# A change to a kernel

A Trainium2 kernel in raw Bass. Each change is traced through the code before it is run; then its result is given, and at the end why.

## The inputs

The reference program's inputs, by name, type and shape:

~~~text
L0_attn_x: float32 [2, 2048, 256]
L0_attn_Wq: float32 [256, 512]
L0_attn_Wk: float32 [256, 512]
L0_attn_Wv: float32 [256, 256]
L0_attn_Wg: float32 [256, 256]
L0_attn_Wgk1: float32 [256, 16]
L0_attn_Wgk2: float32 [16, 512]
L0_attn_bgk2: float32 [512]
L0_attn_Wo: float32 [256, 256]
L0_attn_gnw: float32 [64]
L0_ffn_Win: float32 [256, 64]
L0_ffn_bin_: float32 [64]
L0_ffn_W1: float32 [64, 16]
L0_ffn_b1: float32 [64, 16]
L0_ffn_W2: float32 [64, 16]
L0_ffn_b2: float32 [64]
L0_ffn_Wout: float32 [64, 256]
L0_ffn_bout: float32 [256]
L0_c: float32 [2, 256]
L0_wmod: float32 [256, 1536]
L1_attn_in_proj_w: float32 [1024, 256]
L1_attn_conv_w: float32 [512, 1, 4]
L1_attn_conv_b: float32 [512]
L1_attn_x_proj_w: float32 [96, 512]
L1_attn_dt_head_w: float32 [512, 64]
L1_attn_dt_head_b: float32 [512]
L1_attn_out_proj_w: float32 [256, 512]
L1_attn_D: float32 [512]
L1_ffn_gate_w: float32 [8, 256]
L1_ffn_w1: float32 [8, 256, 1024]
L1_ffn_w2: float32 [8, 1024, 256]
L1_c: float32 [2, 256]
L1_wmod: float32 [256, 1536]
~~~

## The kernel

This version passes the check below. Parts that the changes do not touch are left out, as marked.

~~~python
from collections import namedtuple
from contextlib import ExitStack
import itertools
import numpy as np
import concourse.bass as bass
from concourse import mybir
F32 = mybir.dt.float32
BF16 = mybir.dt.bfloat16
U32 = mybir.dt.uint32
I32 = mybir.dt.int32
F32R = mybir.dt.float32r
ALU = mybir.AluOpType
ACT = mybir.ActivationFunctionType
AX_X = mybir.AxisListType.X
P = 128
B, T, D = 2, 2048, 256
DC = D // P
TB = 256
NB = B * T // TB
BPB = T // TB
NT = TB // P
H, DK, DV, LR = 4, 128, 64, 16
# ... lines 23 to 27 left out
DI, DS, DR, DCV = 512, 16, 64, 4
# ... lines 29 to 31 left out
NL = B * E
TT = T // P
LB = E * TT
LT = B * LB
# ... lines 36 to 38 left out
LOOKS = BITS // 2
# ... lines 40 to 47 left out
STEPS = 64
AT = dict(
    stat_a=0, ln_a=2, rows_a=4, turn_a=6, mod_a=7, low=8, v=17, lr=14, v_s=17, z=21, abs=21, exl=23, gk=27, G0=27,
    G1=28, eG0=25, eG1=27, ends=28, q0=31, k0=33, queries0=36, keys0=36, sc0=39, kgt0=38,
    scored0=42, kv0=42, q1=44, queries1=45, states0=51, k1=48, keys1=51, sc1=54, kgt1=54, scored1=53, kv1=55, g=58,
# ... lines 53 to 55 left out
    xs0=45, xs1=46, inz0=50, sz0=46, dkq_mm=50, dkq=52, inz1=51, sz1=52, kturn=53, kk=53, dt0=53, dt1=55, sig0=54,
# ... lines 57 to 59 left out
PER_BLOCK = dict(
# ... lines 61 to 63 left out
    v_mm=1, v_s=2, g_mm=1, sg=1, q_mm=2, k_mm=2, qg=2, kin=2, kgt_mm=2, kgt=2, att_mm0=1, att_mm1=1, att=2, kv_mm=2,
    state=NCH * H, o_mm=1, o_sq=1, ms_mm=1, ms_ln=1, rms=1, o_n=1, og=1, wo_mm=1,
    win_mm=1, ffn_s=1, relu=FJ, facc=FJ, wout_mm=1,
    halo=1, in_x=2, x_cp=6, tail=1, conv=(DCV - 1) * DT, xs=2, in_z=2, sz=2, dkq_mm=1, dkq=1, kq_out=16,
# ... lines 68 to 70 left out
PER_BLOCK.update({f"ln{n}_{what}": 1 for n in "abcd" for what in ("rows",)})
# ... lines 72 to 109 left out
FOLD_SIZES = [("c0", DC * B), ("c1", DC * B), ("wo", DC * D), ("wout2", D), ("bout", D), ("outproj", DT * D)]
CONST_AT, CONST_W = layout(CONST_SIZES)
# ... lines 112 to 121 left out
SEL_AT, SEL_W = layout([(name, n) for name, n, _ in SEL_TILES])
EARLY_CONSTS = SEL_AT["prob"][0]
NEAR = 2 * TT
BANK_AT, _ = layout([("sums", P), ("bitsu", 3 * LOOKS), ("step", 1), ("one", 1), ("red", TT), ("a", P), ("b", P)])
class Selection:
    def __init__(self, nc, sem, home, scores, ones_s, ident_s):
        self.nc, self.sem, self.scores, self.ones_s, self.ident_s = nc, sem, scores, ones_s, ident_s
# ... lines 129 to 133 left out
        views = {name: tile(name, dt) for name, _, dt in SEL_TILES}
# ... lines 135 to 156 left out
    def pe_step(self, pe, b, n, bank):
        sem, cnt = self.sem, self.cnt
        pe.wait_ge(sem("selected"), b * SUMS + n)
        if n == 1:
            last = pe.transpose(bank[:, 0:P], self.pl[:, b * LB:(b + 1) * LB], self.ident_s)
# ... lines 162 to 168 left out
        else:
            last = pe.transpose(bank[:, 0:P], self.run, self.ident_s)
        last.then_inc(sem("sel_sums"), 1)
    def dve_step(self, dve, b, n, bank):
        sem, seg, thr, cand, cnt = self.sem, self.seg, self.thr, self.cand, self.cnt
# ... lines 174 to 183 left out
        def look(i):
            do(dve.tensor_tensor(cand, thr.broadcast_to([P, 3]), bitsu[:, i * 3:i * 3 + 3], ALU.bitwise_or))
            for j in range(3):
                last = dve.tensor_scalar(self.hit[:, j, :], seg, cand[:, j:j + 1].bitcast(F32), 0.0, ALU.is_ge,
                                         ALU.add, accum_out=cnt[:, j:j + 1])
            last.then_inc(sem("selected"), 1)
        def settle(i):
            do(dve.tensor_scalar(self.passed, bank[:, 0:3], float(K), self.bitsf[:, i * 3:i * 3 + 1], ALU.is_ge, ALU.mult))
# ... lines 192 to 263 left out
    def place(self, dve, k, bank=None):
# ... lines 265 to 303 left out
def build(nc, x_in, consts, weights, folds, wmod0, wmod1, w1_d, w2_d, out):
    xn_d = nc.dram_tensor("xn_rows", (B * T, D), F32, kind="Internal").ap()
    x_rows = x_in.rearrange("b t d -> (b t) d")
    out_rows = out.rearrange("b t d -> (b t) d")
    with ExitStack() as top:
# ... lines 309 to 311 left out
        def sem(name):
            if name not in names:
                names[name] = top.enter_context(nc.semaphore(name))
            return names[name]
        scores = keep("scores", [P, B * TT * E])
        fixed = keep("fixed", [P, FIXED_W])
        ident_s, ones_s = (fixed[:, CONST_AT[n][0]:CONST_AT[n][0] + P] for n in ("ident", "ones"))
        col1 = keep("col1", [P, 6 * DC * B])
        gb1 = keep("gb1", [P, B * D])
# ... lines 321 to 323 left out
        select = Selection(nc, sem, W, scores, ones_s, ident_s)
        w_ds = (("w1_in", w1_d), ("w2_in", w2_d))
        with nc.Block() as block:
            last = layers(nc, block, sem, x_rows, consts, weights, folds, wmod0, wmod1, out_rows, xn_d,
                          scores, fixed, ones_s, ident_s, col1, gb1, W, w_in, xg, select, w_ds)
            experts(nc, block, sem, select, last, w_ds, w_in, xg, out_rows, xn_d, ident_s, col1, gb1)
LastTurns = namedtuple("LastTurns", "sp pe act dve pool")
def layers(nc, block, sem, x_rows, consts, weights, folds, wmod0, wmod1, out_rows, xn_d,
           scores, fixed, ones_s, ident_s, col1, gb1, W, w_in, xg, select, w_ds):
    with ExitStack() as ctx:
# ... lines 334 to 346 left out
        wo_g = sb("wo_g", [P, B, DC, D])
        wout_g = sb("wout_g", [P, B, D])
        bout_g = sb("bout_g", [3 * 32, B, 2, D], BF16)
# ... lines 350 to 352 left out
        oproj_g = sb("oproj_g", [P, B, DT, D])
        dskip = sb("dskip", [P, DT, P])
        col0 = sb("col0", [P, 6 * DC * B])
# ... lines 356 to 361 left out
        def modcol(col, what, c, b):
            return col[:, bass.ds((what * DC + c) * B + b, 1)]
# ... lines 364 to 380 left out
        kgt = xg[:, 1].rearrange("p s d -> p (s d)").rearrange("p (t h n) -> p t h n", t=NT, h=H)
        att = sb("att", [P, NT, H, CH])
        S = sb("S", [P, 2 + NCH, H * DV])
# ... lines 384 to 393 left out
        dkq = sb("dkq", [P, TB])
# ... lines 395 to 401 left out
        EARLY = [("wmod", 2 * DC * 6 * D), ("fold", FOLD_W), ("silr", 2 * B * DC * P), ("gabs", 4 * B * D), ("gsig", 4 * B * D),
                 ("gmul", 3 * B * D), ("wo_n", DC * D), ("bg", B * D)]
# ... lines 404 to 415 left out
        silr = part(early_at, "silr").rearrange("p (l b c n) -> p l b c n", l=2, b=B, c=DC)
        gabs, gsig = (part(early_at, name).rearrange("p (g n) -> p g n", g=4) for name in ("gabs", "gsig"))
        gmul = part(early_at, "gmul").rearrange("p (g n) -> p g n", g=3)
        bg = part(early_at, "bg").rearrange("p (b n) -> p b n", b=B)
        silc = sb("silc", [P, 2, DC * B])
        bpart = sb("bpart", [P, B, D], BF16)
# ... lines 422 to 432 left out
        pD = [ps(f"pD{i}", [P, 512]) for i in range(2)]
        pY = ps("pY", [P, NT, DI])
# ... lines 435 to 443 left out
        def x_at(it, t, n=1):
            return xt[:, bass.ds((it % XBUF) * (NT * D) + t * D, n * D)]
        def turn2(buf, it, n, at=0, size=None):
# ... lines 447 to 475 left out
        def turn(pe, it, n, rows, bank):
            pe.wait_ge(sem(f"ln{n}_rows"), it + 1)
            for c in range(DC):
                for t in range(NT):
                    i = pe.transpose(bank[:, c * TB + t * P:c * TB + (t + 1) * P], rows[:, t, c * P:(c + 1) * P],
                                     ident_s[:, :])
# ... lines 482 to 490 left out
        def attn_pe(pe, it, n):
            def scores_of(hp):
                pe.wait_ge(sem("kin"), it * 2 + hp + 1)
                for t in range(NT):
                    for h2 in range(2):
                        i = pe.transpose(pA[1 - hp][:, (t * 2 + h2) * P:(t * 2 + h2 + 1) * P],
                                         kin[:, 2 * hp + h2, t * P:(t + 1) * P], ident_s[:, :])
# ... lines 498 to 504 left out
            def added_of(hp):
                pe.wait_ge(sem("kgt"), it * 2 + hp + 1)
                for t in range(NT):
                    for h2 in range(2):
                        h = 2 * hp + h2
                        i = pe.matmul(pA[1 - hp][:, :].rearrange("p (c h n) -> p c h n", h=2, n=DV)[:, 2 * t:2 * t + 2, h2, :],
                                      kgt[:, t, h, :], vh[:, t, :, h * DV:(h + 1) * DV], start=True, stop=True)
                i.then_inc(sem("kv_mm"), 1)
            def summed_over(bank, hp):
                for h2 in range(2):
                    h = 2 * hp + h2
                    for t in range(NT):
                        i = pe.matmul(bank[:, h2 * TB + t * P:h2 * TB + (t + 1) * P],
                                      lz[:, (t * H + h) * DK:(t * H + h + 1) * DK], upto_s[:, :], start=True, stop=True)
                i.then_inc(sem("cum_mm"), 1)
            if n == AT["turn_a"]:
                after(pe, "x_attn", it)
                turn(pe, it, "a", xnA, pA[0])
            if n == AT["low"]:
                after(pe, "og", it)
                if it == 1:
                    pe.wait_ge(sem("weights_in"), 16)
                pe.wait_ge(sem("hT_a"), (it + 1) * DC)
                for c in range(DC):
                    for t in range(NT):
                        i = pe.matmul(pA[1][t * LRQ:t * LRQ + LR, 0:P], wgk1[:, c, :], hA[:, c, t * P:(t + 1) * P],
                                      start=(c == 0), stop=(c == DC - 1), skip_group_check=True)
                i.then_inc(sem("low_rank"), 1)
            if n == AT["v"]:
                pe.wait_ge(sem("hT_a"), (it + 1) * DC)
                for t in range(NT):
                    for c in range(DC):
                        i = pe.matmul(pA[0][:, t * D:(t + 1) * D], hA[:, c, t * P:(t + 1) * P], wv[:, c, :],
                                      start=(c == 0), stop=(c == DC - 1))
                i.then_inc(sem("v_mm"), 1)
            if n == AT["z"]:
                pe.wait_ge(sem("lr"), it + 1)
                pe.wait_ge(sem("v_s"), it * 2 + 1)
                for t in range(NT):
                    rows = slice(t * LRQ, t * LRQ + LR + 1)
                    pe.matmul(pA[t][:, :], lr[rows, :], wgk2[rows, :], start=True, stop=True)\
                        .then_inc(sem("z"), 1)
            if n == AT["G0"]:
                pe.wait_ge(sem("gk"), it + 1)
                summed_over(pA[1], 0)
            if n == AT["G1"]:
                summed_over(pA[0], 1)
            if n == AT["q0"]:
                pe.wait_ge(sem("eG"), it * 2 + 1)
                project(pe, wq, pA[1], 0, "q_mm")
            if n == AT["k0"]:
                pe.wait_ge(sem("eG"), it * 2 + 2)
                project(pe, wk, pA[0], 0, "k_mm")
            if n == AT["sc0"]:
                scores_of(0)
            if n == AT["kv0"]:
                added_of(0)
            if n == AT["q1"]:
                pe.wait_ge(sem("att"), it * 2 + 1)
                project(pe, wq, pA[0], 1, "q_mm")
# ... lines 565 to 571 stand in the diff
            if n == AT["g"]:
                pe.wait_ge(sem("att"), it * 2 + 2)
                for m in range(DC):
                    for c in range(DC):
                        i = pe.matmul(pA[1][:, m * TB:(m + 1) * TB], wg[:, c, m * P:(m + 1) * P], hA[:, c, :],
                                      start=(c == 0), stop=(c == DC - 1))
                i.then_inc(sem("g_mm"), 1)
            if n == AT["o"]:
                pe.wait_ge(sem("state"), it * 16 + 16)
                def o_of(hp, c, h2):
                    return pA[0][h2 * DV:(h2 + 1) * DV, hp * TB + c * CH:hp * TB + (c + 1) * CH]
                for hp in range(2):
                    for c in range(NCH):
                        for h2 in range(2):
                            h = 2 * hp + h2
                            pe.matmul(o_of(hp, c, h2), S[:, 1 + c, h * DV:(h + 1) * DV], qg[:, h, c * CH:(c + 1) * CH],
                                      start=True, stop=False, skip_group_check=True)
                        for h2 in range(2):
                            h = 2 * hp + h2
                            i = pe.matmul(o_of(hp, c, h2), vh[:, c // 2, c % 2, h * DV:(h + 1) * DV], att[:, c // 2, h, :],
                                          start=False, stop=True, skip_group_check=True)
                i.then_inc(sem("o_mm"), 1)
            if n == AT["ms"]:
                pe.wait_ge(sem("sg"), it + 1)
                pe.wait_ge(sem("o_sq"), it + 1)
                pe.matmul(pA[1][:, :], headones[:, :], o_q, start=True, stop=True).then_inc(sem("ms_mm"), 1)
            if n == AT["wo"]:
                if it == 1:
                    pe.wait_ge(sem("folded"), 2)
                pe.wait_ge(sem("og"), it + 1)
                wof = wo_g[:, :, :, :].rearrange("p b c n -> p (b c n)")
                for t in range(NT):
                    for c in range(DC):
                        i = pe.matmul(pA[0][:, t * D:(t + 1) * D], og[:, c * TB + t * P:c * TB + (t + 1) * P],
                                      wof[:, bass.ds((batch(it) * DC + c) * D, D)],
                                      start=(c == 0), stop=(c == DC - 1))
                i.then_inc(sem("wo_mm"), 1)
        def project(pe, wt, bank, hp, done):
            for h2 in range(2):
                h = 2 * hp + h2
                for c in range(DC):
                    i = pe.matmul(bank[:, h2 * TB:(h2 + 1) * TB], wt[:, c, h * DK:(h + 1) * DK], hA[:, c, :],
                                  start=(c == 0), stop=(c == DC - 1))
            i.then_inc(sem(done), 1)
        def attn_act(act, it, n):
            def turned(hp):
                act.wait_ge(sem("kgt_mm"), it * 2 + hp + 1)
                act.activation(kgt[:, :, 2 * hp:2 * hp + 2, :],
                               pA[1 - hp][:, :].rearrange("p (t h n) -> p t h n", t=NT, h=2), ACT.Copy, scale=KV_SCALE)\
                    .then_inc(sem("kgt"), 1)
            def two(x, hp):
                return flat(x[:, 2 * hp:2 * hp + 2, :])
            def decays(hp):
                act.wait_ge(sem("cum_mm"), it * 2 + hp + 1)
                act.activation(two(qg, hp), pA[1 - hp][:, :], ACT.Exp, scale=1.0 / GN)
                act.activation(two(kin, hp), pA[1 - hp][:, :], ACT.Exp, scale=-1.0 / GN).then_inc(sem("eG"), 1)
            if n == AT["ln_a"]:
                ln_scale(act, it, "a")
            if n == AT["rows_a"]:
                after(act, "turn_a", it)
                ln_rows(act, it, "a", lambda t: x_at(it, t), xnA)
            if n == AT["mod_a"]:
                after(act, "g_mm", it)
                modulate(act, it, "a", pA[0], col0, 1, 0, hA)
            if n == AT["lr"]:
                act.wait_ge(sem("low_rank"), it + 1)
                for t in range(NT):
                    rows = slice(t * LRQ, t * LRQ + LR)
                    i = act.activation(lr[rows, :], pA[1][rows, 0:P], ACT.Copy)
                i.then_inc(sem("lr"), 1)
            if n == AT["v_s"]:
                act.wait_ge(sem("v_mm"), it + 1)
                after(act, "o_mm", it)
                for half in range(2):
                    r = slice(half * CH, (half + 1) * CH)
                    i = act.activation(vh[r, :, half, :], pA[0][r, :].rearrange("p (t n) -> p t n", t=NT), ACT.Copy)
                i.then_inc(sem("v_s"), 1)
            if n == AT["abs"]:
                after(act, "og", it)
                for t in range(NT):
                    act.wait_ge(sem("z"), it * 2 + t + 1)
                    act.activation(lz[:, t * H * DK:(t + 1) * H * DK], pA[t][:, :], ACT.Abs).then_inc(sem("z_read"), 1)
            if n == AT["exl"]:
                act.wait_ge(sem("z_read"), it * 2 + 2)
                act.activation(lz[:, :], lz[:, :], ACT.Exp, scale=-1.0).then_inc(sem("z_exp"), 1)
                act.wait_ge(sem("z_exp"), it + 1)
                act.activation(lz[:, :], lz[:, :], ACT.Ln, bias=ones_s[:, 0:1]).then_inc(sem("z_ln"), 1)
            if n == AT["S0"]:
                settled(act)
                act.wait_ge(sem("state"), it * 16)
                after(act, "o_mm", it)
                act.activation(S[:, 1, :], flat(S[:, :, :])[:, bass.ds(later(it) * ((1 + NCH) * H * DV), H * DV)], ACT.Copy)\
                    .then_inc(sem("v_s"), 1)
# ... lines 665 to 671 stand in the diff
                act.activation(glast[:, :, :], qg[:, :, :].rearrange("p h (c t) -> p h c t", t=CH)[:, :, :, CH - 1],
                               ACT.Copy, scale=1.0 / KV_SCALE).then_inc(sem("glast"), 1)
            if n == AT["sg"]:
                act.wait_ge(sem("g_mm"), it + 1)
                act.activation(sg[:, :], pA[1][:, :], ACT.Silu).then_inc(sem("sg"), 1)
            if n == AT["o_sq"]:
                act.wait_ge(sem("o_mm"), it + 1)
                act.activation(o_q, pA[0][:, :], ACT.Square).then_inc(sem("o_sq"), 1)
            if n == AT["rms"]:
                act.preload_act_table_set("natural_log_exp_and_others")
                act.wait_ge(sem("ms_mm"), it + 1)
                act.activation(pA[1][:, :], pA[1][:, :], ACT.Ln, bias=epst[:, :], scale=1.0 / DV).then_inc(sem("ms_ln"), 1)
                act.wait_ge(sem("ms_ln"), it + 1)
                act.activation(pA[1][:, :], pA[1][:, :], ACT.Exp, scale=-0.5).then_inc(sem("rms"), 1)
        def attn_dve(dve, it, n):
            def pair(x, hp):
                return x[:, 2 * hp:2 * hp + 2, :].rearrange("p h t -> p (h t)")
            def queries(hp):
                dve.wait_ge(sem("q_mm"), it * 2 + hp + 1)
                dve.scalar_tensor_tensor(pair(qg, hp), pA[1 - hp][:, :], DK ** -0.5, pair(qg, hp), ALU.mult, ALU.mult)\
                    .then_inc(sem("qg"), 1)
            def keys(hp):
                dve.wait_ge(sem("k_mm"), it * 2 + hp + 1)
                dve.tensor_tensor(pair(kin, hp), pA[0][:, :], pair(kin, hp), ALU.mult).then_inc(sem("kin"), 1)
            def states(hp):
                if hp == 0:
                    dve.wait_ge(sem("v_s"), it * 2 + 2)
                dve.wait_ge(sem("kv_mm"), it * 2 + hp + 1)
                two = slice(2 * hp * DV, 2 * (hp + 1) * DV)
                for c in range(NCH):
                    added = pA[1 - hp][:, c * 2 * DV:(c + 1) * 2 * DV]
                    if c > 0:
                        dve.wait_ge(sem("state"), it * 16 + hp * 8 + 2 * c)
                    dve.scalar_tensor_tensor(added, S[:, 1 + c, two], KV_SCALE, added, ALU.mult, ALU.add)\
                        .then_inc(sem("state"), 1)
                    dve.wait_ge(sem("state"), it * 16 + hp * 8 + 2 * c + 1)
                    dve.tensor_tensor(S[:, 2 + c, two].rearrange("p (h n) -> p h n", h=2),
                                      added.rearrange("p (h n) -> p h n", h=2),
                                      glast[:, 2 * hp:2 * hp + 2, c].unsqueeze(2).broadcast_to([P, 2, DV]), ALU.mult)\
                        .then_inc(sem("state"), 1)
            def scored(hp):
                settled(dve)
                dve.wait_ge(sem(f"att_mm{hp}"), it + 1)
                dve.copy_predicated(att[:, :, 2 * hp:2 * hp + 2, :],
                                    causal[:, :].rearrange("p (t h n) -> p t h n", t=NT, h=2),
                                    pA[hp][:, 0:2 * NT * CH].rearrange("p (t h n) -> p t h n", t=NT, h=2))\
                    .then_inc(sem("att"), 1)
            if n == AT["stat_a"]:
                settled(dve)
                dve.wait_ge(sem("x_in"), (it + 1) * 16)
                ln_stats(dve, it, "a", lambda t: x_at(it, t))
            if n == AT["gk"]:
                dve.wait_ge(sem("z_ln"), it + 1)
                for t in range(NT):
                    at = slice(t * H * DK, (t + 1) * H * DK)
                    i = dve.scalar_tensor_tensor(lz[:, at], pA[t][:, :], 0.0, lz[:, at], ALU.min, ALU.subtract)
                i.then_inc(sem("gk"), 1)
            if n == AT["queries0"]:
                dve.wait_ge(sem("glast"), it + 1)
                queries(0)
# ... lines 732 to 752 left out
        def front_pe(pe, it, n, back):
            def halves(out, kp, src):
                for k2 in range(2):
                    for t in range(NT):
                        i = pe.transpose(out[:, k2 * TB + t * P:k2 * TB + (t + 1) * P],
                                         src[:, t, (2 * kp + k2) * P:(2 * kp + k2 + 1) * P], ident_s[:, :])
# ... lines 759 to 807 left out
            if n == AT["kturn"]:
                settled(pe)
                pe.wait_ge(sem("dkq"), it + 1)
                for t in range(NT):
                    i = pe.transpose(pB[0][:, t * 2 * DS:(t + 1) * 2 * DS], dkq[P - 2 * DS:, t * P:(t + 1) * P],
                                     ident_s[P - 2 * DS:, P - 2 * DS:])
                i.then_inc(sem("k_turn"), 1)
            for t in range(NT):
                if n == AT[f"dt{t}"]:
# ... lines 817 to 820 left out
                    pe.matmul(pB[1 - t][:, :], dkq[0:DR + 1, t * P:(t + 1) * P], dthead[0:DR + 1, :],
# ... lines 822 to 826 left out
        def front_act(act, it, n):
# ... lines 828 to 894 left out
            if n == AT["dkq"]:
# ... lines 896 to 898 left out
                act.activation(dkq[:, :], pB[0][:, 0:TB], ACT.Identity, bias=row64[:, :]).then_inc(sem("dkq"), 1)
# ... lines 900 to 914 left out
        def front_dve(dve, it, n, back):
# ... lines 916 to 970 left out
            if n == (AT["u"] if it > 1 else STEPS):
# ... lines 972 to 978 left out
        def scan_pe(pe, it, n):
            half = nth(n, "dec", 2)
            if 0 <= half < 2 * DS:
# ... lines 982 to 985 left out
                for k2 in range(2):
                    for t in range(NT):
                        i = pe.transpose(pD[h][:, k2 * TB + t * P:k2 * TB + (t + 1) * P],
                                         decT[:, m % 2, t, (2 * h + k2) * P:(2 * h + k2 + 1) * P], ident_s[:, :])
                i.then_inc(sem("dec_mm"), 1)
            for t in range(NT):
                if n == AT[f"open{t}"]:
                    pe.wait_ge(sem("xs"), it * 2 + 2)
                    pe.wait_ge(sem("yz"), it * 2 - 1 + t)
                    for k in range(DT):
                        i = pe.matmul(pY[:, t, k * P:(k + 1) * P], xs[:, k, t * P:(t + 1) * P], dskip[:, k, :],
# ... lines 997 to 999 left out
            if 0 <= piece < 2 * DS:
# ... lines 1001 to 1003 left out
                for k in range(DT):
                    i = pe.matmul(pY[:, t, k * P:(k + 1) * P], sq[:, m % 2, k, t * P:(t + 1) * P], ident_s[:, :],
# ... lines 1006 to 1023 left out
        def scan_dve(dve, it, n):
            half = nth(n, "scan", 2)
            if 0 <= half < 2 * DS:
# ... lines 1027 to 1031 left out
                for k2 in range(2):
                    k = 2 * h + k2
                    run = st[:, m % 4, k, :]
                    dve.tensor_tensor_scan(run, pD[h][:, k2 * TB:(k2 + 1) * TB], run,
# ... lines 1036 to 1055 left out
        def back_pe(pe, it, n, front):
            for kp in range(2):
                if n == AT[f"yt{kp}"]:
# ... lines 1059 to 1067 left out
                    for k2 in range(2):
                        for t in range(NT):
                            i = pe.transpose(pB[0][:, k2 * TB + t * P:k2 * TB + (t + 1) * P],
                                             tmpT[:, t, (2 * kp + k2) * P:(2 * kp + k2 + 1) * P], ident_s[:, :])
# ... lines 1072 to 1081 left out
        def back_act(act, it, n, front):
            for kp in range(2):
                if n == AT[f"yT{kp}"]:
                    act.wait_ge(sem("y_turn"), it * 2 + kp + 1)
                    act.wait_ge(sem("conv"), upto(it + 1) * 12 + 12)
                    act.activation(yT[:, 2 * kp:2 * kp + 2, :], pB[0][:, :].rearrange("p (k t) -> p k t", k=2), ACT.Copy)\
                        .then_inc(sem("yT"), 1)
            if n == AT["ln_d"]:
                ln_scale(act, it, "d")
            if n == AT["rows_d"]:
                act.wait_ge(sem("rows_out"), it * 16)
                act.wait_ge(sem("turn_d"), it)
                ln_rows(act, it, "d", lambda t: xo[:, t, :], xnC)
        def back_dve(dve, it, n):
            for t in range(NT):
                if n == AT[f"yz{t}"]:
                    dve.wait_ge(sem("summed"), it * 2 * DS + 2 * DS - 1 + t)
                    dve.wait_ge(sem("y_turn"), it * 2)
                    dve.tensor_tensor(tmpT[:, t, :], pY[:, t, :], turn2(szT, it, NT * DI, t * DI, DI), ALU.mult)\
                        .then_inc(sem("yz"), 1)
            if n == AT["x_scan"]:
                dve.wait_ge(sem("out_mm"), it + 1)
                dve.wait_ge(sem("x_out"), it * 16)
                dve.wait_ge(sem("lnd_rows"), it)
                dve.tensor_tensor(flat(xo[:, :, :]), x_at(it, 0, NT), pB[0][:, :], ALU.add).then_inc(sem("x_scan"), 1)
                settled(dve)
                dve.wait_ge(sem("x_scan"), it + 1)
                ln_stats(dve, it, "d", lambda t: xo[:, t, :])
        def gate_pe(pe, it, n, front):
            if n == AT["turn_d"]:
                if front is not None:
                    pe.wait_ge(sem("hT_b"), (front + 1) * DC)
                else:
                    pe.wait_ge(sem("u"), (NB + 1) * 2)
                turn(pe, it, "d", xnC, pB[0])
            if n == AT["score"]:
                pe.wait_ge(sem("hT_d"), (it + 1) * DC)
                for t in range(NT):
                    for c in range(DC):
                        i = pe.matmul(pB[0][:, t * E:(t + 1) * E], hD[:, c, t * P:(t + 1) * P], gate[:, c, :],
                                      start=(c == 0), stop=(c == DC - 1))
                i.then_inc(sem("score_mm"), 1)
        def gate_act(act, it, n):
            if n == AT["mod_d"]:
                act.wait_ge(sem("score_mm"), it)
                act.wait_ge(sem("turn_a"), upto(it + 4) + 1)
                modulate(act, it, "d", pB[0], col1, 4, 3, hD)
            if n == AT["scores"]:
                act.wait_ge(sem("score_mm"), it + 1)
                act.activation(scores[:, bass.ds((it - 1) * (NT * E), NT * E)], pB[0][:, 0:NT * E], ACT.Copy)\
                    .then_inc(sem("scores"), 1)
        MODS = ((0, 1), (3, 4))
        def mod_cols(pe, layer, whats):
            for what in whats:
                for m in (what * DC, what * DC + 1):
                    for c in range(DC):
                        i = pe.matmul(pD[0][:, layer * 6 * DC * B + m * B:layer * 6 * DC * B + (m + 1) * B],
                                      wmod[:, layer, c, m * P:(m + 1) * P], silc[:, layer, c * B:(c + 1) * B],
                                      start=(c == 0), stop=(c == DC - 1))
# ... lines 1141 to 1146 stand in the diff
                pe.wait_ge(sem("cols"), 1)
                mod_cols(pe, 0, MODS[1]).then_inc(sem("modcols"), 1)
            for half, at in enumerate(MODS_AT):
                if n == at:
                    if half == 0:
                        pe.wait_ge(sem("wmod1_in"), 16)
                        pe.wait_ge(sem("cols"), 2)
                    i = mod_cols(pe, 1, MODS[half])
                    if half == 1:
                        i.then_inc(sem("modcols"), 1)
            for g, at in enumerate(ROWS_AT):
                if n == at:
                    pe.wait_ge(sem("silr"), 2 * B * DC)
                    if g == 3:
                        pe.wait_ge(sem("grows"), 3)
                    layer, what = g // 2, 2 + g % 2 * 3
                    for b in range(B):
                        for c in range(DC):
                            i = pe.matmul((pY[:, 0], pY[:, 1], pD[1], pY[:, 0])[g][:, b * D:(b + 1) * D], silr[:, layer, b, c, :],
                                          wmod[:, layer, c, what * D:(what + 1) * D], start=(c == 0), stop=(c == DC - 1))
                    i.then_inc(sem("rows"), 1)
        def early_act(act, n):
            for g, at in enumerate(ROWS_AT):
                if n == at + 2:
                    act.wait_ge(sem("rows"), g + 1)
                    act.activation(gabs[:, g, :], (pY[:, 0], pY[:, 1], pD[1], pY[:, 0])[g][:, 0:B * D], ACT.Abs)\
                        .then_inc(sem("gabs"), 1)
        def mod_read(dve, n, layer, whats):
            dve.wait_ge(sem("modcols"), n)
            col = (col0, col1)[layer]
            a, b = whats[0] * DC * B, (whats[-1] + 1) * DC * B
            dve.tensor_copy(col[:, a:b], pD[0][:, layer * 6 * DC * B + a:layer * 6 * DC * B + b]).then_inc(sem("cols"), 1)
        def early_dve(dve, n):
            def plus_one(col, what):
                at = col[:, what * DC * B:(what + 1) * DC * B]
                dve.tensor_scalar(at, at, 1.0, None, ALU.add)
            if n == 2:
                mod_read(dve, 1, 0, MODS[0])
                dve.wait_ge(sem("cols"), 1)
                at = col0[:, DC * B:2 * DC * B]
                dve.tensor_scalar(at, at, 1.0, None, ALU.add).then_inc(sem("tail0"), 1)
            if n == 4:
                dve.wait_ge(sem("fixed_in"), 16)
                dve.tensor_copy(causal[:, :], fx("causal"))
                dve.wait_ge(sem("silc"), 2)
                for layer in range(2):
                    for b in range(B):
                        for c in range(DC):
                            dve.tensor_scalar(silr[:, layer, b, c, :], fx("ones"), silc[:, layer, c * B + b:c * B + b + 1],
                                              None, ALU.mult).then_inc(sem("silr"), 1)
            if n == 24:
                mod_read(dve, 2, 0, MODS[1])
                dve.wait_ge(sem("cols"), 2)
                plus_one(col0, 4)
            if n == MODS_AT[1] + 2:
                mod_read(dve, 3, 1, MODS[0])
                mod_read(dve, 3, 1, MODS[1])
                dve.wait_ge(sem("cols"), 4)
                plus_one(col1, 1)
                plus_one(col1, 4)
            for g, at in enumerate(ROWS_AT):
                if n == at + 4:
                    dve.wait_ge(sem("gabs"), g + 1)
                    dve.tensor_scalar(gsig[:, g, :], (pY[:, 0], pY[:, 1], pD[1], pY[:, 0])[g][:, 0:B * D], 0.0, 2.0, ALU.is_ge,
                                      ALU.mult).then_inc(sem("grows"), 1)
                    dve.tensor_scalar(gabs[:, g, :], gabs[:, g, :], 0.25, None, ALU.max).then_inc(sem("grows"), 1)
                    dve.wait_ge(sem("grows"), 3 * g + 2)
                    to = gmul[:, g, :] if g < 3 else gb1[:, :]
                    dve.scalar_tensor_tensor(to, gsig[:, g, :], -1.0, gabs[:, g, :], ALU.add, ALU.mult)\
                        .then_inc(sem("grows"), 1)
            if n == FOLDS_AT[0]:
                dve.wait_ge(sem("fold_in"), 16)
                dve.wait_ge(sem("weights2_in"), 16)
                dve.tensor_scalar(wo_n[:, :, :].rearrange("p c n -> p (c n)"), fo("wo"), w("gnw"), None, ALU.mult)\
                    .then_inc(sem("folded"), 1)
                dve.wait_ge(sem("folded"), 1)
                dve.wait_ge(sem("grows"), 3)
                for b in range(B):
                    for c in range(DC):
                        i = dve.tensor_tensor(wo_g[:, b, c, :], wo_n[:, c, :], gmul[:, 0, b * D:(b + 1) * D], ALU.mult)
                i.then_inc(sem("folded"), 1)
                dve.scalar_tensor_tensor(b1s[:, :], w("w1"), w("bin"), w("b1"), ALU.mult, ALU.add).then_inc(sem("tail0"), 1)
                for k in range(DT):
                    dve.tensor_scalar(dskip[:, k, :], fx("ident"), w("dskip")[:, k:k + 1], None, ALU.mult)
            if n == FOLDS_AT[1]:
                dve.wait_ge(sem("grows"), 6)
                for b in range(B):
                    gb0 = gmul[:, 1, b * D:(b + 1) * D]
                    dve.tensor_tensor(wout_g[:, b, :], fo("wout2"), gb0, ALU.mult)
                    i = dve.tensor_tensor(bg[:, b, :], fo("bout"), gb0, ALU.mult)
                i.then_inc(sem("folded"), 1)
            for part, at in enumerate(FOLDS_AT[2:5]):
                if n == at:
                    dve.wait_ge(sem("folded"), 3 + 2 * part)
                    dve.tensor_copy(bpart[:, :, :], bg[:, :, :]).then_inc(sem("folded"), 1)
                    dve.wait_ge(sem("folded"), 3 + 2 * part + 1)
                    row = slice(32 * part, 32 * part + 1)
                    for t in range(NT):
                        dve.tensor_copy(bout_g[row, :, t, :], bpart[row, :, :])
                    dve.tensor_tensor(bg[:, :, :], bg[:, :, :], bpart[:, :, :], ALU.subtract).then_inc(sem("folded"), 1)
            if n == OUT_AT:
                dve.wait_ge(sem("grows"), 9)
                for b in range(B):
                    for k in range(DT):
                        i = dve.tensor_tensor(oproj_g[:, b, k, :], fo("outproj")[:, k * D:(k + 1) * D],
                                              gmul[:, 2, b * D:(b + 1) * D], ALU.mult)
                i.then_inc(sem("early"), 1)
        STEPS_AT = [(NB - 1, n) for n in (17, 27, 29, 36, 52, 57, 63)]
        STEPS_AT += [(NB, n) for n in (5, 9, 14, 22, 30, 35, 38, 45, 52, 56, 58, 62)]
        STEPS_AT += [(NB + 1, n) for n in (0, 3)]
        PLACES_AT = [(NB + 1, 13), (NB + 1, 13)]
        TURNS_AT = [(NB + 1, 13), (NB + 1, 22)]
        READS_AT = [(NB + 1, 13), (NB + 1, 25)]
        def choose_dve(dve, i, n):
            for step, at in enumerate(STEPS_AT):
                if (i, n) == at:
                    select.dve_step(dve, 0, step, pA[0])
            for k in range(2):
                if (i, n) == PLACES_AT[k]:
                    select.place(dve, k, pA[0])
                if (i, n) == READS_AT[k]:
                    select.slots(dve, k, pA[1])
        def choose_pe(pe, i, n):
            for step, (turn_at, at) in enumerate(STEPS_AT[1:]):
                if (i, n) == ((turn_at, at - 1) if at else (turn_at - 1, STEPS - 1)) and 1 <= step <= SUMS:
                    select.pe_step(pe, 0, step, pA[0])
            for k in range(2):
                if (i, n) == TURNS_AT[k]:
                    select.pe_slots(pe, k, pA[1])
        def blocks_of(i, stages):
            return [i + d if s in stages else None for s, d in (("A", 2), ("F", 1), ("S", 0), ("C", -1), ("G", -2))]
        def turn_pe(pe, i, stages, steps=range(STEPS)):
            a, f, s, c, g = blocks_of(i, stages)
            if i == 0:
                pe.wait_ge(sem("weights2_in"), 16)
            if i == 1:
                pe.wait_ge(sem("early"), 1)
            for n in steps:
                if i < 1:
                    early_pe(pe, n + (i + 1) * STEPS)
                for it, m in ((c, n + STEPS), (s, n), (f, n - STEPS)):
                    if it is not None:
                        scan_pe(pe, it, m)
                for it, m in ((s, n + STEPS), (f, n)):
                    if it is not None:
                        front_pe(pe, it, m, c)
                if c is not None:
                    back_pe(pe, c, n, f)
                if g is not None:
                    gate_pe(pe, g, n + STEPS, f)
                for it, m in ((f, n + STEPS), (a, n)):
# ... lines 1298 to 1303 stand in the diff
                act.wait_ge(sem("weights2_in"), 16)
            if i == 1:
                act.wait_ge(sem("early"), 1)
            for n in steps:
                if i < 1:
                    early_act(act, n + (i + 1) * STEPS)
                for it, m in ((c, n + STEPS), (s, n), (f, n - STEPS)):
                    if it is not None:
                        scan_act(act, it, m)
                for it, m in ((s, n + STEPS), (f, n)):
                    if it is not None:
                        front_act(act, it, m)
                if c is not None:
                    back_act(act, c, n, f)
                if g is not None:
                    gate_act(act, g, n + STEPS)
                for it, m in ((f, n + STEPS), (a, n)):
                    if it is not None:
                        attn_act(act, it, m)
                if (i, n) == (NB - 1, STEPS_AT[0][1] + 4):
                    select.act_exp(act, 0)
        def turn_dve(dve, i, stages, steps=range(STEPS)):
            a, f, s, c, g = blocks_of(i, stages)
            for n in steps:
                if i < 1:
                    early_dve(dve, n + (i + 1) * STEPS)
                for it, m in ((c, n + STEPS), (s, n), (f, n - STEPS)):
                    if it is not None:
                        scan_dve(dve, it, m)
                for it, m in ((s, n + STEPS), (f, n)):
                    if it is not None:
                        front_dve(dve, it, m, c)
                if c is not None:
                    back_dve(dve, c, n)
                for it, m in ((f, n + STEPS), (a, n)):
                    if it is not None:
                        attn_dve(dve, it, m)
                choose_dve(dve, i, n)
        def turn_pool(pool, i, stages, steps=range(STEPS)):
            a, f, s, c, g = blocks_of(i, stages)
            for n in steps:
                for it, m in ((c, n + STEPS), (s, n), (f, n - STEPS)):
                    if it is not None:
                        scan_pool(pool, it, m)
        def turn_sp(sp, i, stages):
            a, f, s, c, g = blocks_of(i, stages)
            def load(it):
                sp.dma_start(x_at(it, 0, NT).rearrange("p (t n) -> p t n", n=D),
                             x_rows[bass.ds((it - 1) * TB, TB), :].rearrange("(t p) n -> p t n", p=P))\
                    .then_inc(sem("x_in"), 16)
            def spread(it, n):
                sp.wait_ge(sem("read_out"), it * DS + n + 1 - SLOTS + 1)
                pair = kq_d[bass.ds(it % 2, 1)].rearrange("o r t -> o (r t)")[:, 2 * n * TB:2 * (n + 2) * TB]
                sp.dma_start(kqb[:, n % SLOTS:n % SLOTS + 2].rearrange("p n w t -> p (n w t)"),
                             pair.broadcast_to([P, 4 * TB]))\
                    .then_inc(sem(f"kq_in{n % SLOTS // 2}"), 16)
            if isinstance(i, int) and i == -1:
                sp.dma_start(fixed[:, :], consts[:, 0:FIXED_W]).then_inc(sem("fixed_in"), 16)
                first = WEIGHT_AT["win2"][0]
                sp.dma_start(W[:, 0:first], weights[:, 0:first]).then_inc(sem("weights_in"), 16)
                mods0 = wmod0.rearrange("(c p) n -> p c n", p=P)
                sp.dma_start(wmod[:, 0, :, 2 * D:], mods0[:, :, 2 * D:]).then_inc(sem("wmod0_in"), 16)
                sp.dma_start(fold[:, 2 * DC * B:], folds[:, 2 * DC * B:]).then_inc(sem("fold_in"), 16)
# ... lines 1367 to 1392 left out
            if f is not None:
                sp.wait_ge(sem("dkq"), f + 1)
                sp.dma_start(kq_d[bass.ds(f % 2, 1)].rearrange("o (n w) t -> w (o n) t", w=2), dkq[P - 2 * DS:, :])\
# ... lines 1396 to 1416 left out
        def _(sp):
            sp.dma_start(fold[:, 0:2 * DC * B], folds[:, 0:2 * DC * B]).then_inc(sem("c_in"), 16)
# ... lines 1419 to 1424 left out
        def _(pe):
            pe.wait_ge(sem("silc"), 2)
            pe.wait_ge(sem("mod0_in"), 16)
            mod_cols(pe, 0, MODS[0]).then_inc(sem("modcols"), 1)
# ... lines 1429 to 1431 left out
        def _(act):
# ... lines 1433 to 1439 left out
        def _(dve):
# ... lines 1441 to 1451 left out
        def _(pool):
# ... lines 1453 to 1456 left out
def experts(nc, block, sem, select, last, w_ds, w_in, xg, out_rows, xn_d, ident_s, col1, gb1):
    with ExitStack() as ctx:
# ... lines 1459 to 1492 left out
        TURN, SCORE = range(0, AT["turn_d"] - STEPS + 2), range(AT["turn_d"] - STEPS + 2, STEPS)
        @block.sync
        def _(sp):
# ... lines 1496 to 1502 left out
        def _(dve):
# ... lines 1504 to 1517 left out
            last.dve(dve, NB + 1, "CG", range(YZ + 1, STEPS))
            for k in range(NL):
                done = FIRST + k * PER_LIST
                for f in range(FT):
# ... lines 1522 to 1527 left out
                    if f == 1:
                        select_step(IN_LIST.get((k, 0)))
                    if f == (FT - 1 if k == 0 else 3) and k + 2 < NL:
                        select.place(dve, k + 2)
                    if f == 5:
                        select_step(IN_LIST.get((k, 1)))
# ... lines 1534 to 1538 left out
                for s in range(SL):
# ... lines 1540 to 1550 left out
                    if s == 0:
                        select_step(IN_LIST.get((k, 2)))
                    if s == (2 if k == 0 else 1) and k + 2 < NL:
                        select.slots(dve, k + 2, pc[:, 1, :])
                    if s == 2:
                        select_step(IN_LIST.get((k, 3)))
        @block.scalar
        def _(act):
# ... lines 1559 to 1563 left out
            def put_piece(k, q):
                if q % (WQ // 2) == 0:
                    act.wait_ge(sem(w_ds[q * 2 // WQ][0]), (k + 1) * 16)
                whole, upper, _ = piece(k % 2, q)
                put(upper, whole)
            def rows_of(k):
                for c in range(DC):
                    act.wait_ge(sem("gt_mm"), k * DC + c + 1)
                    sc, sh = ((what * DC + c) * B + k // E for what in (4, 3))
# ... lines 1573 to 1583 left out
            for k in range(NL):
# ... lines 1585 to 1599 left out
                if k == 0:
                    act.preload_act_table_set("natural_log_exp_and_others")
                    last.act(act, NB + 1, "CG", range(LN, STEPS))
# ... lines 1603 to 1613 left out
        def _(pe):
            def turned(k):
                pe.wait_ge(sem(f"rows_in{k % 2}"), (k // 2 + 1) * SL * 16)
                for c in range(DC):
                    for s in range(SL):
                        m = pe.transpose(pt[:, c, s * P:(s + 1) * P], xg[:, k % 2, s, c * P:(c + 1) * P], ident_s)
# ... lines 1620 to 1634 left out
            last.pe(pe, NB + 1, "CG", range(YT + 1, STEPS))
            for k in range(NL):
                pe.wait_ge(sem("hg_split"), (k + 1) * DC)
                pe.wait_ge(sem("w_split"), k * WQ + WQ // 2)
                for f in range(FT):
# ... lines 1640 to 1645 left out
                    if f == 1:
                        select_step(IN_LIST.get((k - 1, 3)))
                    if f == 4:
                        select_step(IN_LIST.get((k, 0)))
# ... lines 1650 to 1654 left out
                for s in range(SL):
# ... lines 1656 to 1666 left out
                    if s == 0:
                        select_step(IN_LIST.get((k, 1)))
                    if s == 2:
                        select_step(IN_LIST.get((k, 2)))
        @block.gpsimd
        def _(pool):
# ... lines 1673 to 1703 left out
def kernel(**inputs):
# ... lines 1705 to 1740 left out
    packed = lambda sizes, parts: np.ascontiguousarray(np.concatenate([parts[n] for n, _ in sizes], axis=1))
# ... lines 1742 to 1748 left out
    args.append(nc.dram_tensor("y_out", (B, T, D), F32, kind="ExternalOutput").ap())
# ... lines 1750 to 1752 left out
~~~

## The check

Each version is built for the chip and then run in the instruction-level simulator with its race detector on. The run must end, and the outputs must be finite and agree with the reference within bounds. A version can fail by a data race, a semaphore race, a deadlock, NaN or inf, wrong values, a read of memory that it has not written, or a refusal by the build. The simulator fills memory that was never written with NaN and refuses most reads of bytes that still belong to an earlier tile.

## Change 1, to the kernel above

~~~diff
--- before.py
+++ after.py
@@ -565,7 +565,7 @@
             if n == AT["k1"]:
                 pe.wait_ge(sem("qg"), it * 2 + 2)
                 project(pe, wk, pA[0], 1, "k_mm")
-            if n == AT["sc1"]:
+            if n == (AT["sc1"] if it != 2 else AT["kturn"] - 1):
                 scores_of(1)
             if n == AT["kv1"]:
                 added_of(1)
@@ -665,7 +665,7 @@
             for hp in range(2):
                 if n == AT[f"eG{hp}"]:
                     decays(hp)
-                if n == AT[f"kgt{hp}"]:
+                if n == (AT[f"kgt{hp}"] if (it, hp) != (2, 1) else AT["dkq"]):
                     turned(hp)
             if n == AT["ends"]:
                 act.wait_ge(sem("eG"), it * 2 + 2)
@@ -1141,6 +1141,10 @@
             return i
         MODS_AT, ROWS_AT, OUT_AT = (52, 62), (34, STEPS + 5, STEPS + 7, STEPS + 20), STEPS + 30
         FOLDS_AT = (44, STEPS + 10, STEPS + 23, STEPS + 24, STEPS + 25)
+        FILLERS = {8: 6, 17: 8, 24: 14, 48: 8, 58: 6, 60: 4, 62: 6, STEPS + 21: 30, STEPS + 34: 6, STEPS + 35: 6, STEPS + 58: 6, STEPS + 62: 16}
+        def filler(pe, n):
+            for _ in range(FILLERS.get(n, 0)):
+                pe.transpose(pD[0][:, 2 * P:3 * P], ident_s[:, :], ident_s[:, :])
         def early_pe(pe, n):
             if n == 22:
                 pe.wait_ge(sem("wmod0_in"), 16)
@@ -1298,6 +1302,8 @@
                     if it is not None:
                         attn_pe(pe, it, m)
                 choose_pe(pe, i, n)
+                if i < 1:
+                    filler(pe, n + (i + 1) * STEPS)
         def turn_act(act, i, stages, steps=range(STEPS)):
             a, f, s, c, g = blocks_of(i, stages)
             if i == 0:
~~~

### Trace

1. Hunks, in order.
 - PE: `scores_of(1)` for block 2 moves from step 54 (`sc1`) to step 52 (`kturn` - 1). It touches `kin`, pA[0], `kgt_mm`, and through unprinted lines `att_mm1`.
 - ACT: `turned(1)` for block 2 moves from 54 to 52 (`dkq`). It reads pA[0], writes `kgt` and increments `kgt`.
 - A new `FILLERS` table and `filler`: PE transposes of `ident_s` into `pD[0][:, 2 * P:3 * P]`, with no wait and no increment.
 - `turn_pe` calls `filler` at the end of each step while `i < 1`.

2. Does the early `scores_of(1)` meet its data? Block 2 is stage A in turn i = 0. PE first runs `project(pe, wk, pA[0], 1, "k_mm")` at 48. DVE runs `keys(1)` at 51, reading pA[0] and raising `kin` to 2*2+2 = 6. The moved body opens with `pe.wait_ge(sem("kin"), it * 2 + hp + 1)`, which is 6, so its pA[0] transposes follow the DVE read. The lines that write the second bank (498 to 504) are left out.

3. Can the move form a cycle? On PE, 52 comes before `kturn` at 53. On ACT, `front_act` runs before `attn_act` within a step, so `dkq` of block 1 is issued before `turned(1)`. That puts `dkq` ahead of ACT's wait for `kgt_mm` 6. PE needs `kin` from DVE step 51, and `kturn` needs a `dkq` already issued. `added_of(1)` at step 55 or so still waits `kgt` 6. The printed waits all point backwards in steps, so no cycle appears.

4. Is the filler operand legal? `ident_s` is P by P in F32 and the output is 128 F32 columns, 256 to 383 of a 512-column tile, one 2 KiB bank. The first filler is at 8, after `turn_a` at 6 has already used `ident_s`. Legal and initialised.

5. Do filler bytes overlap `mod_cols` results? 6*DC*B = 24 columns per layer, two layers give columns 0 to 47. Columns 256 to 383 are disjoint, and those groups end before a filler in program order, so values survive.

6. Is the bank itself free? The Trainium skill on PSUM says that TensorE writing and VectorE reading one bank × quadrant at once is a collision even at disjoint columns. Each filler must therefore be ordered against DVE's `tensor_copy` from pD[0] in `mod_read`.
 - Filler 8 (6 transposes): PE at `low` = 8 waits `hT_a` for block 1. ACT's `modulate` uses `col0`, filled by the first `mod_read` at DVE step 2. The body of `modulate` is unseen, but PE also precedes the filler only by this chain; it plausibly covers this one.
 - Filler 17: the same read is already behind it, by the same chain.

7. Filler 24 (14 transposes). PE at 22 runs `pe.wait_ge(sem("cols"), 1)` and `mod_cols(pe, 0, MODS[1]).then_inc(sem("modcols"), 1)`, making `modcols` 2. DVE at 24 runs `mod_read(dve, 2, 0, MODS[1])`: wait `modcols` 2, then read pD[0] columns 12 to 19, then `cols` 2. Turn -1 carries stage A only, block 1. Attention has `z` at 21 and `G0` at 27 on PE, so no attention wait lies at 22, 23 or 24. PE goes from the increment straight to 14 writes of pD[0], while that same increment releases the DVE read. The first PE wait for `cols` 2 is at `MODS_AT[0]` = 52. Nothing orders read and filler.

8. Does the existing code order this bank despite disjoint columns? Columns 0 to 7 and 12 to 19 are disjoint, yet PE waits `cols` 1 before the second group and `cols` 2 before layer 1. Those waits keep PE out of the bank during a DVE read; the filler skips them.

9. Filler 62 (6 transposes) repeats the pattern. `early_pe` at 62 raises `modcols` to 3, DVE at 64 waits 3 and reads twice, and `filler` follows the increment in the same step. No printed wait between them depends on `cols` 3 or 4.

10. Fillers at STEPS+58 and STEPS+62 could also meet block 1's first `dec` transposes in pD[0], since `scan_pe` runs with n - 64. The value of `dec` is left out, so this stays open.

11. Ranking: the moved score pair closes on `kin` and on the order of `dkq`. The filler at 24 is met first: PE writes and DVE reads one bank of pD[0], both released by `modcols` 2, with no ordering. The bytes are disjoint, so values would stay right in the simulator; the expected report is a PSUM bank conflict, a data race. The remaining doubt is whether the detector counts disjoint columns of one bank.

Verdict before the run: it fails with a data race (chance of passing: 24 in 100).

### Result

The version failed with a data race.

~~~text
PsumBankConflict: PSUM bank conflict (core 0): DVE READ(pD0) and the earlier PE WRITE(pD0) both use PSUM bank 4, partitions 0-31, and nothing orders them: the earlier instruction is PE instruction #58 and engine DVE is only synchronized with PE instructions through #44.
Prior Instruction I-563 :  PE Matmult out=[dt.float32@pD0_set+256:[[512, 128], [1, 128]]] in=[dt.float32@fixed_set:[[769, 128], [1, 128]], dt.float32@fixed_set:[[769, 128], [1, 128]]] start_tensor_calc=True stop_tensor_calc=True is_transpose=True tile_size=(128, 128) tile_position=(0, 0) 
Current Instruction I-13749 : DVE TensorCopy wait:S[modcols]>=2 out=[dt.float32@col0_set+12:[[24, 128], [1, 8]]] in=[dt.float32@pD0_set+12:[[512, 128], [1, 8]]]  update:S[cols]++1
~~~

## Trying a fix

Step 7 found this fault: PE instruction #58 is the last of the 14 transposes at step 24, while the DVE TensorCopy waits only for `modcols` 2, reached at #44. Step 9 names the same slip at step 62. PE needs `cols` 2 before filler 24; filler 62 can precede its group.

~~~diff
--- before.py
+++ after.py
@@ -1142,6 +1142,8 @@
         MODS_AT, ROWS_AT, OUT_AT = (52, 62), (34, STEPS + 5, STEPS + 7, STEPS + 20), STEPS + 30
         FOLDS_AT = (44, STEPS + 10, STEPS + 23, STEPS + 24, STEPS + 25)
-        FILLERS = {8: 6, 17: 8, 24: 14, 48: 8, 58: 6, 60: 4, 62: 6, STEPS + 21: 30, STEPS + 34: 6, STEPS + 35: 6, STEPS + 58: 6, STEPS + 62: 16}
+        FILLERS = {8: 6, 17: 8, 24: 14, 48: 8, 58: 6, 60: 4, 61: 6, STEPS + 21: 30, STEPS + 34: 6, STEPS + 35: 6, STEPS + 58: 6, STEPS + 62: 16}
         def filler(pe, n):
+            if n == 24:
+                pe.wait_ge(sem("cols"), 2)
             for _ in range(FILLERS.get(n, 0)):
                 pe.transpose(pD[0][:, 2 * P:3 * P], ident_s[:, :], ident_s[:, :])
~~~

The wait puts all 14 transposes after the DVE read that raises `cols` to 2. DVE likely needs no later PE work to reach that read. The 6 transposes moved to step 61 precede the increment of `modcols` to 3 in program order, so they need no wait. The main remaining risk is at STEPS + 58 and STEPS + 62: if the left-out value of `dec` places the first scan transposes before them, pD[0] is overwritten or raced. Chance of passing: 66 in 100.

The patched version passed the check.

The patched version passed, so the wait for `cols` 2 cures the reported race. It gives up the overlap of the 14 transposes with the DVE read. By the printed order, moving them to step 27, behind the `gk` wait, would also serve, since DVE raises `gk` after that read; this was not run. The move from 62 to 61 was not tested alone. That the wait is free of deadlock rested partly on left-out lines. The patched version was not run on a chip.

## Why change 1 failed

The rule that decides is on the Trainium skill's PSUM page: two engines on one bank × quadrant need ordering, disjoint columns included. Before the change, PE's waits for `cols` protected these lines, with no pD[0] write in between. A chip is exposed too: when the accesses overlap, the skill page gives `PSUM_COLLISION`, status 1004 and wrong read data. Chip behaviour here: not run.

The trace in hindsight. The forecast of the trace was right. Step 7 decided it, and step 6 supplied the bank rule.

Step 11 is false in "both released by `modcols` 2": only the DVE read waits for it, while the fillers wait for nothing and merely follow the increment on PE.

Step 3 is too wide in "all point backwards in steps": at step 52 ACT's `turned(1)` waits for `kgt_mm` from `scores_of(1)`, which PE issues in the same step. That wait closes no cycle, because PE's part waits only for earlier work in the printed lines.

The result settles step 11's doubt: disjoint columns of one bank are reported. Step 9's second conflict, at filler 62, was not shown by any run; the patched version issues those fillers at step 61, before the increment.

Step 2 (lines 498 to 504), step 6 (`modulate`, "plausibly") and step 10 (`dec`) rested on left-out lines. The patched version keeps the moved score pair and the fillers at 8, 17, STEPS + 58 and STEPS + 62, and it passed, so the check found no fault there. The value of `dec` stays unseen.

To carry over. When dummy PE work is added to a PSUM tile, list every other engine's read or write of that bank in the same quadrants, whatever the columns, and find what orders each against the new write, for example a PE wait that covers the access before the new write, or a wait on the other engine for an increment attached to the new write itself or to a later PE matmul or transpose. An increment that PE itself just issued releases the reader but does not hold back PE's next instructions.
